# A change to a kernel

A Trainium2 kernel in Tile for eight cores. Each change is traced through the code before it is run; then its result is given, and at the end why.

## The inputs

From the reference program:

~~~python
kernel_name = 'mk_xattn_ffn_d1_seqx_r4_b8bc81'
~~~

The reference program's inputs, by name, type and shape, before any split over the cores:

~~~text
x: bfloat16 [8, 112, 1024]
ctx_4096: bfloat16 [8, 375, 1024]
L0_xattn_Wq: bfloat16 [1024, 4096]
L0_xattn_Wk: bfloat16 [1024, 512]
L0_xattn_Wv: bfloat16 [1024, 512]
L0_xattn_Wo: bfloat16 [4096, 1024]
L0_ffn_gate_w: bfloat16 [1024, 8]
L0_ffn_up_w: bfloat16 [1024, 2048]
L0_ffn_down_w: bfloat16 [2048, 1024]
L0_ffn_fc1_w: bfloat16 [1024, 512]
L0_ffn_fc2_w: bfloat16 [512, 1024]
L0_ffn_expert_w: bfloat16 [512, 512]
L0_ffn_ln_gamma: bfloat16 [1024]
L0_ffn_ln_beta: bfloat16 [1024]
~~~

## The kernel

This version passes the check below.

~~~python
import contextlib
import ml_dtypes
import numpy as np
import concourse.bass as bass
import concourse.tile as tile
from concourse import mybir
from concourse.libnrt import (
    PhysicalAddress,
    TRN2_NUM_CORES_PER_NODE,
    get_dma_mask_from_physical,
    logical_to_physical_core_id,
)
from concourse.kernels.custom_comms.operand import DstId, remote_transfer
BF = mybir.dt.bfloat16
F32 = mybir.dt.float32
ACTF = mybir.ActivationFunctionType
ALU = mybir.AluOpType
AX = mybir.AxisListType
D = 1024
NT = 112
NC_ = 375
KV = NT + NC_
KVP = 512
H2 = NT // 2
EPS = 1e-5
XPAD = 384
LAP = XPAD - NC_
CN = ((128, 128, 128, KV - XPAD), (128, 128, NC_ - 256, NT))
CS = ((0, 128, 256, XPAD), (0, 128, 256, NC_))
def input_shard_spec():
    pair = ("core_a", "core_b")
    return {
        "x": (pair, None, None),
        "ctx_4096": (pair, None, None),
        "L0_xattn_Wq": (None, "hbm"),
        "L0_xattn_Wk": (None, "hbm"),
        "L0_xattn_Wv": (None, "hbm"),
        "L0_xattn_Wo": ("hbm", None),
    }
def _arm_info(arm):
    rank = arm.logical % 8
    first = arm.logical - rank
    phys = [
        logical_to_physical_core_id(
            (first + r) % TRN2_NUM_CORES_PER_NODE, arm.node_id_4, trn_type="TRN2"
        )
        for r in range(8)
    ]
    return rank, phys
def _engines(ps, pd, n=16):
    mask = get_dma_mask_from_physical(ps, pd)
    mine = [e for e in range(16) if mask >> e & 1][:n]
    return sum(1 << e for e in mine), len(mine)
def kernel(tc, ins, outs):
    nc = tc.nc
    x_in, ctx_in = ins["x"], ins["ctx_4096"]
    wq_in, wk_in, wv_in, wo_in = (ins["L0_xattn_" + n] for n in ("Wq", "Wk", "Wv", "Wo"))
    f = {n: ins["L0_ffn_" + n] for n in ("gate_w", "up_w", "down_w", "fc1_w", "fc2_w", "expert_w", "ln_gamma", "ln_beta")}
    out = outs[0]
    ET = mybir.EngineType
    ident_d = nc.inline_tensor(np.eye(128).astype(ml_dtypes.bfloat16), name="ident_table")
    nc.scalar.preload_act_table_set("natural_log_exp_and_others")
    with (
        tc.sbuf_pool(name="w", bufs=1) as wp,
        tc.sbuf_pool(name="work", bufs=2) as sp,
        tc.psum_pool(name="psc", bufs=2) as p_sc,
        tc.psum_pool(name="ppt", bufs=2) as p_pt,
        tc.psum_pool(name="pav", bufs=1) as p_av,
        tc.psum_pool(name="pmm", bufs=3) as p_mm,
        tc.tile_pool(name="dram", bufs=1, space=bass.MemoryType.DRAM) as dp,
    ):
        def pers(name, shape, dt=BF, tag=None):
            return wp.tile(shape, dt, name=name, tag=tag or name)
        ident = pers("ident", [128, 128])
        ones = pers("ones", [128, 128])
        onesm = pers("onesm", [128, 128])
        xin = pers("xin", [NT, 2, D])
        wkv = pers("wkv", [128, 2, 8, 256], tag="WKV")
        wk, wv = wkv[:, 0], wkv[:, 1]
        wq = [pers("wq0", [128, 8, 1024], tag="W1"), pers("wq1", [128, 8, 1024], tag="W2")]
        wo = [pers("wo0", [128, 16, 512]), pers("wo1", [128, 16, 512])]
        up = [pers("up0", [128, 8, 1024]), pers("up1", [128, 8, 1024])]
        hTb = [pers("hT0", [128, 8, XPAD], tag="HT0"), pers("hT1", [128, 8, XPAD])]
        ctxs = [(0, 128), (128, 128), (256, NC_ - 256)]
        hT = [[h[:, :, o + a:o + a + n] for a, n in ctxs] for h, o in zip(hTb, (0, LAP))]
        xT = pers("xT", [128, 8, 2, NT])
        q0 = pers("q0", [128, 2, 8, NT])
        q1 = pers("q1", [128, 2, 2, 8, H2])
        kT = [pers("kT_0", [128, 2, KV]), pers("kT_1", [128, 2, KV])]
        v = [pers("v_0", [128, 4, 256]), pers("v_1", [128, 4, 256])]
        a0 = pers("a0", [128, 16, NT])
        a1 = pers("a1", [128, 2, 2, 8, H2])
        part = [pers(f"part{t}", [128, 8, H2]) for t in range(2)]
        recv = [pers(f"recv{t}", [128, 8, H2]) for t in range(2)]
        own0 = pers("own0", [128, 8, H2], F32)
        probs = [pers(f"probs{i}", [128, KVP]) for i in range(6)]
        gamma = pers("gamma", [H2, D])
        beta = pers("beta", [H2, D])
        epst = pers("epst", [128, 1], F32)
        gate = pers("gate", [128, 8, 8])
        exw = pers("exw", [128, 4, 512])
        HALVES, WHOLE = [slice(0, 512), slice(512, D)], [slice(0, D)]
        groups = [(0, 0, H2, WHOLE), (1, 0, H2, HALVES)]
        gath = [[dp.tile([8, g[2], p.stop - p.start], BF, name=f"gath{i}{j}") for j, p in enumerate(g[3])]
                for i, g in enumerate(groups)]
        dma = nc.sync.dma_start
        wkr = wk_in.rearrange("(k p) n -> p k n", p=128)
        adma = nc.scalar.dma_start
        rows = ctx_in.rearrange("b s d -> (b s) d")
        def ctx_load(c):
            nc.sync.dma_start_transpose(out=hTb[0][:, :, c * 128:(c + 1) * 128], in_=rows[c * 128:(c + 1) * 128, :])
        ctx_load(0)
        adma(out=wk, in_=wkr)
        pid = nc.sync.partition_id()
        own = (pid & 1) * H2
        oth = H2 - own
        dma(out=xin[0:H2], in_=x_in[:, bass.ds(oth, H2), :].rearrange("b s d -> s b d"))
        dma(out=xin[H2:NT], in_=x_in[:, bass.ds(own, H2), :].rearrange("b s d -> s b d"))
        ctx_load(1)
        ctx_load(2)
        dma(out=ident[:], in_=ident_d[:])
        dma(out=wv, in_=wv_in.rearrange("(k p) n -> p k n", p=128))
        pid_a = nc.scalar.partition_id()
        wqv = wq_in.rearrange("(k p) n -> p k n", p=128)
        for i in range(4):
            dma(out=wq[0][:, :, i * 256:(i + 1) * 256], in_=wqv[:, :, i * 256:(i + 1) * 256])
        nc.sync.dma_start_transpose(out=hTb[1][:], in_=rows[2 * NC_ - XPAD:2 * NC_, :])
        nc.vector.memset(probs[0][:], 0.0)
        nc.gpsimd.memset(epst[:], EPS)
        nc.gpsimd.memset(ones[:], 1.0)
        nc.gpsimd.memset(onesm[:], 1.0 / D)
        for t in probs[1:]:
            nc.gpsimd.memset(t[:, KV:KVP], 0.0)
        mm = nc.tensor.matmul
        def rstd_of(mv, n):
            rstd = sp.tile([n, 1], F32, name="rstd", tag="rstd")
            nc.scalar.activation(rstd[:], mv[:, 1:2], ACTF.Ln, bias=epst[0:n], scale=1.0)
            nc.scalar.activation(rstd[:], rstd[:], ACTF.Exp, scale=-0.5)
            return rstd
        def aggr(st, n):
            mv = sp.tile([n, 2], F32, name="mv", tag="mv")
            nc.vector.bn_aggr(mv[:], st[:].rearrange("p a b -> p (a b)"))
            return mv
        xn, ln1 = [], {}
        def ln1_stats(b):
            st = sp.tile([NT, 2, 6], F32, name="st", tag="bnst")
            for i in range(2):
                nc.vector.bn_stats(st[:, i, :], xin[:, b, i * 512:(i + 1) * 512])
            ln1[b] = aggr(st, NT)
        def ln1_stats_act(b):
            junk = sp.tile([NT, D], BF, name="junk", tag="xn", bufs=3)
            sums = sp.tile([NT, 2], F32, name="sums", tag="sums")
            nc.scalar.activation(junk[:], xin[:, b, :], ACTF.Copy, accum_out=sums[:, 0:1])
            nc.scalar.activation(junk[:], xin[:, b, :], ACTF.Square, accum_out=sums[:, 1:2])
            mv = sp.tile([NT, 2], F32, name="mv", tag="mv")
            sq = sp.tile([NT, 1], F32, name="msq", tag="msq")
            nc.vector.tensor_scalar(mv[:], sums[:], 1.0 / D, None, op0=ALU.mult)
            nc.vector.tensor_tensor(sq[:], mv[:, 0:1], mv[:, 0:1], op=ALU.mult)
            nc.vector.tensor_tensor(mv[:, 1:2], mv[:, 1:2], sq[:], op=ALU.subtract)
            nc.vector.tensor_scalar(mv[:, 1:2], mv[:, 1:2], 0.0, None, op0=ALU.max)
            ln1[b] = mv
        def ln1_norm(b):
            mv = ln1[b]
            rstd = rstd_of(mv, NT)
            t = sp.tile([NT, D], BF, name=f"xn{b}", tag="xn", bufs=3)
            nc.vector.tensor_scalar(t[:], xin[:, b, :], mv[:, 0:1], rstd[:], op0=ALU.subtract, op1=ALU.mult)
            xn.append(t)
        evac_turn = [0]
        early = [True]
        def evac(dst, src):
            evac_turn[0] ^= 1
            if evac_turn[0] or early[0]:
                nc.scalar.copy(dst, src)
            else:
                nc.vector.tensor_copy(dst, src)
        def x_transpose(b):
            def go():
                ps = p_mm.tile([128, 8, 128], BF, name="tps", tag="mm")
                for k in range(8):
                    nc.tensor.transpose(ps[:, k, 0:NT], xn[b][:, k * 128:(k + 1) * 128], ident[0:NT, 0:NT])
                if b == 0:
                    nc.vector.tensor_copy(xT[:, :, b, :], ps[:, :, 0:NT])
                    nc.vector.tensor_copy(hTb[0][:, :, NC_:XPAD], ps[:, :, 0:LAP])
                else:
                    nc.scalar.copy(xT[:, :, b, :], ps[:, :, 0:NT])
            return go
        def k_ctx(b, c):
            def go():
                ps = p_mm.tile([128, 2, 128], F32, name="kps", tag="mm")
                n = ctxs[c][1]
                for h in range(2):
                    for k in range(8):
                        mm(ps[:, h, 0:n], wk[:, k, h * 128:(h + 1) * 128], hT[b][c][:, k, :], start=(k == 0), stop=(k == 7))
                evac(kT[b][:, :, c * 128:c * 128 + n], ps[:, :, 0:n])
            return go
        def k_x(h):
            def go():
                ps = p_mm.tile([128, 2, NT], F32, name="kxps", tag="mm")
                for k in range(8):
                    mm(ps[:].rearrange("p b n -> p (b n)"), wk[:, k, h * 128:(h + 1) * 128],
                       xT[:, k].rearrange("p b n -> p (b n)"), start=(k == 0), stop=(k == 7))
                nc.vector.tensor_copy(kT[0][:, h, NC_:KV], ps[:, 0, :])
                nc.scalar.copy(kT[1][:, h, NC_:KV], ps[:, 1, :])
            return go
        def v_proj(b, c):
            def go():
                ps = p_mm.tile([128, 512], F32, name="vps", tag="mm")
                n = CN[b][c]
                for k in range(8):
                    if c == 3:
                        lhs = xT[:, k, b, NT - n:NT]
                    elif b == 0:
                        lhs = hTb[0][:, k, c * 128:(c + 1) * 128]
                    else:
                        lhs = hT[b][c][:, k, :]
                    mm(ps[0:n, 0:256], lhs, wv[:, k, :], start=(k == 0), stop=(k == 7))
                evac(v[b][0:n, c, :], ps[0:n, 0:256])
            return go
        SC = float(1.0 / np.sqrt(128.0))
        def q_proj(kv, g):
            def go():
                ps = p_mm.tile([128, 2, 2, NT], F32, name="qps", tag="mm")
                for i in range(2):
                    for k in range(8):
                        mm(ps[:, i].rearrange("p b n -> p (b n)"), wq[kv][:, k, (g + i) * 128:(g + i + 1) * 128],
                           xT[:, k].rearrange("p b n -> p (b n)"), start=(k == 0), stop=(k == 7))
                nc.vector.tensor_scalar(q0[:, kv, g:g + 2, :], ps[:, :, 0, :], SC, None, op0=ALU.mult)
                nc.scalar.mul(
                    q1[:, kv, :, g:g + 2, :].rearrange("p t g n -> p g t n"),
                    ps[:, :, 1, :].rearrange("p g (t n) -> p g t n", t=2), SC)
            return go
        def q_early(g):
            def go():
                ps = p_mm.tile([128, 2, 168], F32, name="qps", tag="mm")
                for i in range(2):
                    for k in range(8):
                        mm(ps[:, i], wq[1][:, k, (g + i) * 128:(g + i + 1) * 128],
                           xT[:, k].rearrange("p b n -> p (b n)")[:, 0:168], start=(k == 0), stop=(k == 7))
                nc.vector.tensor_scalar(q0[:, 1, g:g + 2, :], ps[:, :, 0:NT], SC, None, op0=ALU.mult)
                nc.scalar.mul(q1[:, 1, 0, g:g + 2, :], ps[:, :, NT:168], SC)
            return go
        def q_late(g):
            def go():
                ps = p_mm.tile([128, 4, H2], F32, name="qps", tag="mm")
                for i in range(4):
                    for k in range(8):
                        mm(ps[:, i], wq[1][:, k, (g + i) * 128:(g + i + 1) * 128], xT[:, k, 1, H2:NT],
                           start=(k == 0), stop=(k == 7))
                nc.scalar.mul(q1[:, 1, 1, g:g + 4, :], ps[:], SC)
            return go
        chunks = []
        for kv in range(2):
            qf = q0[:, kv].rearrange("p g n -> p (g n)")
            af = a0[:, kv * 8:(kv + 1) * 8, :].rearrange("p g n -> p (g n)")
            for j in range(7):
                chunks.append((0, kv, 128, qf[:, j * 128:(j + 1) * 128], af[:, j * 128:(j + 1) * 128]))
        for js in (range(4), range(4, 7)):
            for kv in range(2):
                qf = q1[:, kv].rearrange("p t g n -> p (t g n)")
                af = a1[:, kv].rearrange("p t g n -> p (t g n)")
                for j in js:
                    chunks.append((1, kv, 128, qf[:, j * 128:(j + 1) * 128], af[:, j * 128:(j + 1) * 128]))
        NCH = len(chunks)
        state, sums_of = {}, {}
        def stage_s(i):
            b, kv, m, q, _ = chunks[i]
            ps = p_sc.tile([128, 512], F32, name="sps", tag="sc")
            mm(ps[0:m, 0:KV], q, kT[b][:, kv, :], start=True, stop=True)
            nm = sp.tile([128, 1], F32, name="nm", tag="nm", bufs=4)
            nc.vector.tensor_reduce(nm[0:m], ps[0:m, 0:KV], axis=AX.X, op=ALU.max, negate=True)
            pr = probs[i % 6]
            rs = sp.tile([128, 1], F32, name="rs", tag="rs", bufs=4)
            nc.scalar.activation(pr[0:m, 0:KV], ps[0:m, 0:KV], ACTF.Exp, bias=nm[0:m], scale=1.0, accum_out=rs[0:m])
            ri = sp.tile([128, 1], F32, name="ri", tag="ri", bufs=4)
            nc.vector.reciprocal(ri[0:m], rs[0:m])
            sums_of[i] = ri
            if b == 0:
                nc.vector.tensor_scalar(pr[:, 0:KV], pr[:, 0:KV], ri[:], None, op0=ALU.mult)
                pt = sp.tile([128, 4, 128], BF, name="ptd", tag="ptd", bufs=5)
                nc.sync.dma_start_transpose(out=pt[:], in_=pr[:])
                state[i] = pt
                return
            dg = sp.tile([128, 128], BF, name="dg", tag="dg", bufs=4)
            nc.vector.tensor_scalar(dg[0:m, 0:m], ident[0:m, 0:m], ri[0:m], None, op0=ALU.mult)
            state[i] = (pr, dg)
        def stage_t(i):
            b, kv, m, _, _ = chunks[i]
            pr, dg = state.pop(i)
            ps = p_pt.tile([128, 4, 128], F32, name="ptps", tag="pt")
            for c in range(4):
                mm(ps[:, c, 0:m], pr[0:m, CS[b][c]:CS[b][c] + 128], dg[0:m, 0:m], start=True, stop=True)
            pt = sp.tile([128, 4, 128], BF, name="pt", tag="pt", bufs=3)
            nc.scalar.copy(pt[:, :, 0:m], ps[:, :, 0:m])
            state[i] = pt
        def stage_v(i):
            b, kv, m, _, dst = chunks[i]
            pt = state.pop(i)
            pl, tg = (p_pt, "pt") if b == 0 else (p_av, "av")
            ps = pl.tile([128, 128], F32, name="avps", tag=tg)
            for c in range(4):
                n = CN[b][c]
                mm(ps[:, 0:m], v[b][0:n, c, kv * 128:(kv + 1) * 128], pt[0:n, c, 0:m], start=(c == 0), stop=(c == 3))
            if b == 0:
                nc.scalar.copy(dst, ps[:, 0:m])
            else:
                nc.vector.tensor_copy(dst, ps[:, 0:m])
        wo_t = {}
        def wo_both(c):
            def go():
                if c % 4 == 0:
                    wo_t[0] = p_mm.tile([128, 4, NT], F32, name="wops", tag="mm")
                ps = wo_t[0]
                for h in range(16):
                    mm(ps[:, c % 4, :], wo[c // 4][:, h, (c % 4) * 128:(c % 4 + 1) * 128], a0[:, h, :],
                       start=(h == 0), stop=False, skip_group_check=True)
                mm(ps[:, c % 4, H2:NT], xin[:, 0, c * 128:(c + 1) * 128], ident[0:NT, H2:NT],
                   start=False, stop=True, skip_group_check=True)
                if c % 4 == 3:
                    nc.vector.tensor_copy(part[0][:, c - 3:c + 1, :], ps[:, :, 0:H2])
                    nc.scalar.copy(own0[:, c - 3:c + 1, :], ps[:, :, H2:NT])
            return go
        def wo_peer(c):
            def go():
                if c == 0:
                    wo_t[1] = p_mm.tile([128, 8, H2], F32, name="wop", tag="mm")
                ps = wo_t[1]
                for h in range(16):
                    mm(ps[:, c, :], wo[c // 4][:, h, (c % 4) * 128:(c % 4 + 1) * 128], a1[:, h // 8, 0, h % 8, :],
                       start=(h == 0), stop=(h == 15))
                if c == 7:
                    evac(part[1][:], ps[:])
            return go
        ffn = {0: {}, 1: {}}
        ffw = {}
        def wo_own(c):
            def go():
                if c == 0:
                    wo_t[2] = p_mm.tile([128, 8, H2], F32, name="woo", tag="mm")
                ps = wo_t[2]
                for h in range(16):
                    mm(ps[:, c, :], wo[c // 4][:, h, (c % 4) * 128:(c % 4 + 1) * 128], a1[:, h // 8, 1, h % 8, :],
                       start=(h == 0), stop=False)
                mm(ps[:, c, :], xin[:, 1, c * 128:(c + 1) * 128], ident[0:NT, H2:NT], start=False, stop=True)
                if c == 7:
                    S = ffn[1]
                    S["x2"] = sp.tile([128, 8, H2], BF, name="x2", tag="x2")
                    S["sq"] = sp.tile([128, 8, H2], BF, name="sq", tag="sq")
                    nc.vector.tensor_tensor(S["x2"][:], ps[:], recv[1][:], op=ALU.add)
                    nc.vector.tensor_tensor(S["sq"][:], S["x2"][:], S["x2"][:], op=ALU.mult)
            return go
        def x2_first():
            S = ffn[0]
            S["x2"] = sp.tile([128, 8, H2], BF, name="x2", tag="x2")
            S["sq"] = sp.tile([128, 8, H2], BF, name="sq", tag="sq")
            nc.gpsimd.tensor_tensor(S["x2"][:], own0[:], recv[0][:], op=ALU.add)
            nc.vector.tensor_tensor(S["sq"][:], S["x2"][:], S["x2"][:], op=ALU.mult)
        def ln2(t):
            S = ffn[t]
            def go():
                ps = p_mm.tile([128, 2, H2], F32, name="lnps", tag="mm")
                for i, s in enumerate((S["x2"], S["sq"])):
                    for k in range(8):
                        mm(ps[:, i, :], onesm[:], s[:, k, :], start=(k == 0), stop=(k == 7))
                mean = sp.tile([128, H2], F32, name="mean", tag="mean")
                var = sp.tile([128, H2], F32, name="var", tag="var")
                yc = sp.tile([128, 8, H2], F32, name="yc", tag="yc", bufs=1)
                nc.vector.tensor_copy(mean[:], ps[:, 0, :])
                nc.vector.tensor_tensor(var[:], mean[:], mean[:], op=ALU.mult)
                nc.vector.tensor_tensor(var[:], ps[:, 1, :], var[:], op=ALU.subtract)
                nc.vector.tensor_scalar(var[:], var[:], 0.0, None, op0=ALU.max)
                nc.scalar.activation(var[:], var[:], ACTF.Ln, bias=epst[:], scale=1.0)
                nc.scalar.activation(var[:], var[:], ACTF.Exp, scale=-0.5)
                nc.vector.tensor_tensor(yc[:], S["x2"][:], mean[:].unsqueeze(1).to_broadcast([128, 8, H2]), op=ALU.subtract)
                S["yT"] = sp.tile([128, 8, H2], BF, name="yT", tag="yT")
                nc.vector.tensor_tensor(S["yT"][:], yc[:], var[:].unsqueeze(1).to_broadcast([128, 8, H2]), op=ALU.mult)
            return go
        tail = [{} for _ in groups]
        def x2_rows(gi):
            t, lo, n, _ = groups[gi]
            G = tail[gi]
            def unit(i):
                def go():
                    if "xb" not in G:
                        G["xb"] = sp.tile([n, D], BF, name="xb", tag="xn", bufs=3)
                    ps = p_sc.tile([n, 512], F32, name="x2ps", tag="sc")
                    for c in range(4):
                        mm(ps[:, c * 128:(c + 1) * 128], ffn[t]["x2"][:, i * 4 + c, lo:lo + n], ident[:], start=True, stop=True)
                    nc.vector.tensor_tensor(G["xb"][:, HALVES[i]], ps[:], beta[0:n, HALVES[i]], op=ALU.add)
                return go
            return [unit(i) for i in range(2)]
        def ffn_units(t):
            S = ffn[t]
            def gate_u():
                ps = p_mm.tile([H2, 8], F32, name="gps", tag="mm")
                for k in range(8):
                    mm(ps[:], S["yT"][:, k, :], gate[:, k, :], start=(k == 0), stop=(k == 7))
                top = sp.tile([H2, 8], F32, name="top", tag="top")
                nc.vector.max(top[:], ps[:])
                rw = sp.tile([H2, 1], F32, name="rw", tag="rw")
                nc.vector.tensor_tensor(rw[:], top[:, 0:1], top[:, 1:2], op=ALU.add)
                dg = sp.tile([H2, H2], BF, name="rwd", tag="rwd")
                nc.vector.tensor_scalar(dg[:], ident[0:H2, 0:H2], rw[:], None, op0=ALU.mult)
                S["dg"] = dg
            def fc1_u():
                ps = p_mm.tile([128, 4, H2], F32, name="f1ps", tag="mm")
                for m in range(4):
                    for k in range(8):
                        mm(ps[:, m, :], ffw["fc1"][:, k, m * 128:(m + 1) * 128], S["yT"][:, k, :], start=(k == 0), stop=(k == 7))
                z = sp.tile([128, 4, H2], BF, name="z", tag="z")
                nc.scalar.copy(z[:], ps[:])
                S["z"] = z
            hid = S["hid"] = sp.tile([128, 16, H2], BF, name="hid", tag="hid")
            def up_u(j):
                def go():
                    ps = p_mm.tile([128, 4, H2], F32, name="ups", tag="mm")
                    for m in range(4):
                        for k in range(8):
                            lo = (j % 2) * 512 + m * 128
                            mm(ps[:, m, :], up[j // 2][:, k, lo:lo + 128], S["yT"][:, k, :],
                               start=(k == 0), stop=(k == 7))
                    r = sp.tile([128, 4, H2], BF, name="relu", tag="relu")
                    nc.scalar.activation(r[:], ps[:], ACTF.Relu)
                    nc.vector.tensor_tensor(hid[:, j * 4:(j + 1) * 4, :], r[:], r[:], op=ALU.mult)
                return go
            def bc_u():
                ps = p_mm.tile([128, H2], F32, name="bcps", tag="mm")
                mm(ps[:], ones[0:H2, :], S["dg"][:], start=True, stop=True)
                bc = sp.tile([128, H2], F32, name="bc", tag="bc")
                nc.vector.tensor_copy(bc[:], ps[:])
                S["bc"] = bc
            def ex_u():
                ps = p_mm.tile([128, 4, H2], F32, name="exps", tag="mm")
                for m in range(4):
                    for k in range(4):
                        mm(ps[:, m, :], exw[:, k, m * 128:(m + 1) * 128], S["z"][:, k, :], start=(k == 0), stop=(k == 3))
                e = sp.tile([128, 4, H2], BF, name="ex", tag="ex")
                nc.vector.tensor_tensor(e[:], ps[:], S["bc"][:].unsqueeze(1).to_broadcast([128, 4, H2]), op=ALU.mult)
                S["ex"] = e
            return dict(gate=gate_u, fc1=fc1_u, up=[up_u(j) for j in range(4)], bc=bc_u, ex=ex_u)
        def tail_units(gi):
            t, lo, n, _ = groups[gi]
            S, G = ffn[t], tail[gi]
            last = gi == len(groups) - 1
            pool, tag = (p_sc, "sc") if gi == 1 else (p_pt, "pt")
            def down_u(c):
                def go():
                    q = c // 2
                    if c % 2 == 0 or last and c == 7:
                        G["dps"] = p_mm.tile([128, 2, n], F32, name="dps", tag="mm")
                    ps = G["dps"]
                    for i in range(16):
                        mm(ps[:, c % 2, :], ffw[f"down{c // 4}"][:, i, (c % 4) * 128:(c % 4 + 1) * 128], S["hid"][:, i, lo:lo + n],
                           start=(i == 0), stop=False)
                    for i in range(4):
                        mm(ps[:, c % 2, :], ffw["fc2"][:, i, c * 128:(c + 1) * 128], S["ex"][:, i, lo:lo + n], start=False, stop=(i == 3))
                    if last and c >= 6:
                        if c == 6:
                            G["sT", q] = sp.tile([128, 2, n], BF, name="sT", tag="sT", bufs=4)
                            nc.scalar.copy(G["sT", q][:, 0, :], ps[:, 0, :])
                        else:
                            nc.vector.tensor_copy(G["sT", q][:, 1, :], ps[:, 1, :])
                    elif c % 2:
                        sT = sp.tile([128, 2, n], BF, name="sT", tag="sT", bufs=4)
                        nc.scalar.copy(sT[:], ps[:])
                        G["sT", q] = sT
                return go
            if last:
                where = [(0, 512), (512, 384), (896, 128)]
            else:
                where = [(0, 512), (512, 512)]
            def back_u(j):
                c0, w = where[j]
                def go():
                    if j == 0:
                        G["st"] = sp.tile([n, len(where), 6], F32, name="fst", tag=f"fst{gi}")
                    pl, tg = (p_av, "av") if last and j == 2 else (pool, tag)
                    ps = G["fin", j] = pl.tile([n, 512], F32, name="finps", tag=tg)
                    for c in range(c0 // 128, (c0 + w) // 128):
                        mm(ps[:, c * 128 - c0:(c + 1) * 128 - c0], G["sT", c // 2][:, c % 2, :], ident[:], start=True, stop=True)
                    nc.vector.bn_stats(G["st"][:, j, :], ps[:, 0:w])
                return go
            def fin_u():
                mv = aggr(G["st"], n)
                rstd = rstd_of(mv, n)
                nmr = sp.tile([n, 1], F32, name="nmr", tag="nmr")
                u = sp.tile([n, D], BF, name="u", tag="nrm")
                r = G["res"] = sp.tile([n, D], BF, name="res", tag="res")
                if last:
                    lo, hi = HALVES
                    ngm = sp.tile([n, 1], F32, name="ngm", tag="ngm")
                    nc.vector.tensor_scalar(ngm[:], mv[:, 0:1], -1.0, None, op0=ALU.mult)
                    nc.vector.scalar_tensor_tensor(u[:, lo], G["fin", 0][:], mv[:, 0:1], gamma[0:n, lo], op0=ALU.subtract, op1=ALU.mult)
                    nc.scalar.activation(nmr[:], ngm[:], ACTF.Identity, scale=rstd[:])
                    for j in (1, 2):
                        c0, w = where[j]
                        nc.scalar.activation(u[:, c0:c0 + w], G["fin", j][:, 0:w], ACTF.Identity, bias=nmr[:], scale=rstd[:])
                    nc.vector.tensor_scalar(u[:, lo], u[:, lo], rstd[:], None, op0=ALU.mult)
                    nc.vector.tensor_tensor(r[:, lo], u[:, lo], G["xb"][:, lo], op=ALU.add)
                    nc.vector.tensor_tensor(u[:, hi], u[:, hi], gamma[0:n, hi], op=ALU.mult)
                    nc.vector.tensor_tensor(r[:, hi], u[:, hi], G["xb"][:, hi], op=ALU.add)
                else:
                    nc.vector.scalar_tensor_tensor(nmr[:], mv[:, 0:1], -1.0, rstd[:], op0=ALU.mult, op1=ALU.mult)
                    for i, h in enumerate(HALVES):
                        nc.scalar.activation(u[:, h], G["fin", i][:], ACTF.Identity, bias=nmr[:], scale=rstd[:])
                    for i, h in enumerate(HALVES):
                        e = nc.vector if i else nc.gpsimd
                        e.tensor_tensor(u[:, h], u[:, h], gamma[0:n, h], op=ALU.mult)
                        e.tensor_tensor(r[:, h], u[:, h], G["xb"][:, h], op=ALU.add)
            return [down_u(c) for c in range(8)], [back_u(j) for j in range(len(where))], fin_u
        GROUPS = [list(range(8))]
        POOL = [mybir.EngineType.Pool]
        NARMS = 4 * TRN2_NUM_CORES_PER_NODE
        coll = contextlib.ExitStack()
        cc = []
        def open_collective():
            cc.append(coll.enter_context(tc.collective(
                replica_groups=GROUPS, shared_outs=[r[:] for r in recv] + [g[:] for gt in gath for g in gt], sems=6)))
        def send_peer(t):
            tcc = cc[0]
            for arm in tc.SwitchCoreId(POOL, n=NARMS):
                rank, phys = _arm_info(arm)
                pd = phys[rank ^ 1]
                mask, n = _engines(phys[rank], pd)
                pa = PhysicalAddress.from_phys(pd)
                tcc.remote_dma_fused([remote_transfer(
                    dst_ids=[DstId(rid=arm.pa.rid, pnc=pa.pnc)], dma_engine_mask=mask,
                    remote_sem=tcc.sems[t].sem, src=part[t][:].rearrange("p a b -> p (a b)"),
                    dst=recv[t][:].rearrange("p a b -> p (a b)"))])
                tcc.wait_inc(tcc.sems[t], n, acquire=[recv[t][:]])
        def send_out(gi):
            tcc = cc[0]
            t, lo, n, pieces = groups[gi]
            res = tail[gi]["res"]
            for arm in tc.SwitchCoreId(POOL, n=NARMS):
                rank, phys = _arm_info(arm)
                for i, p in enumerate(pieces):
                    sem = tcc.sems[2 + gi + i]
                    if rank == 0:
                        total = sum(_engines(phys[r], phys[0])[1] for r in range(1, 8))
                        tcc.wait_inc(sem, total, acquire=[gath[gi][i][:]])
                    else:
                        mask, ne = _engines(phys[rank], phys[0])
                        pa = PhysicalAddress.from_phys(phys[0])
                        tcc.remote_dma_fused([remote_transfer(
                            dst_ids=[DstId(rid=arm.pa.rid, pnc=pa.pnc)], dma_engine_mask=mask,
                            remote_sem=sem.sem, src=res[:, p], dst=gath[gi][i][rank, :, :])])
            nc.sync.dma_start(out=out[t, lo:lo + n, :], in_=res[:])
            ov = out[:].rearrange("(k b) s d -> b k s d", b=2)
            for i, p in enumerate(pieces):
                gv = gath[gi][i][:].rearrange("(k h) s d -> h k s d", h=2)
                nc.sync.dma_start(out=ov[t, :, H2 + lo:H2 + lo + n, p], in_=gv[1], cond=(pid == 0))
                if gi == 0:
                    nc.sync.dma_start(out=ov[t, 1:4, lo:lo + n, p], in_=gv[0, 1:4], cond=(pid == 0))
                else:
                    nc.scalar.dma_start(out=ov[t, 1:4, lo:lo + n, p], in_=gv[0, 1:4], cond=(pid_a == 0))
        with tc.manual_schedule(engines={ET.PE, ET.Activation, ET.DVE, ET.SP}):
            wps = p_mm.tile([128, 512], F32, name="wps", tag="mm")
            def warm(n):
                for _ in range(n):
                    mm(wps[:], probs[0][:, 0:128], probs[0][:], start=True, stop=True)
            warm(10)
            ln1_stats(0)
            k_ctx(0, 0)()
            ln1_stats_act(1)
            ln1_norm(0)
            ln1_norm(1)
            warm(3)
            k_ctx(0, 1)()
            k_ctx(0, 2)()
            v_proj(0, 0)()
            x_transpose(0)()
            x_transpose(1)()
            v_proj(0, 1)()
            pieces = []
            def later(tile_, rows_, cols, src):
                def go(after=None):
                    t, view = tile_(), src()
                    dst = t[:, rows_, cols]
                    if after is not None:
                        nc.vector.tensor_copy(dst[0:1, 0, 0:1], after)
                    dma(out=dst, in_=view)
                pieces.append(go)
            def made(name, shape, tag):
                if name not in ffw:
                    ffw[name] = pers(name, shape, tag=tag)
                return ffw[name]
            def weight(tile_, src, nk, step, col0, ncol):
                for k in range(0, nk, step):
                    later(tile_, slice(k, k + step), slice(0, ncol),
                          lambda k=k: src.rearrange("(k p) n -> p k n", p=128)[:, k:k + step, col0:col0 + ncol])
            for i in range(4):
                later(lambda: wq[1], slice(0, 8), slice(i * 256, (i + 1) * 256),
                      lambda i=i: wqv[:, :, 1024 + i * 256:1024 + (i + 1) * 256])
            for i in range(2):
                weight(lambda i=i: wo[i], wo_in, 16, 2, i * 512, 512)
            weight(lambda: made("fc1", [128, 8, 512], "HT0"), f["fc1_w"], 8, 4, 0, 512)
            weight(lambda: gate, f["gate_w"], 8, 8, 0, 8)
            for i in range(2):
                weight(lambda i=i: up[i], f["up_w"], 8, 2, i * 1024, 1024)
            weight(lambda: exw, f["expert_w"], 4, 4, 0, 512)
            weight(lambda: made("down0", [128, 16, 512], "W1"), f["down_w"], 16, 4, 0, 512)
            weight(lambda: made("fc2", [128, 4, 1024], "WKV"), f["fc2_w"], 4, 2, 0, 1024)
            for i in range(2):
                later(lambda: made("down1", [128, 16, 512], "W2"), slice(0, 16), slice(i * 256, (i + 1) * 256),
                      lambda i=i: f["down_w"].rearrange("(k p) n -> p k n", p=128)[:, :, 512 + i * 256:768 + i * 256])
            for p in pieces[:4]:
                p()
            del pieces[:4]
            early[0] = False
            for h in range(2):
                k_x(h)()
            v_proj(0, 2)()
            v_proj(0, 3)()
            for g in range(0, 4, 2):
                q_proj(0, g)()
        with tc.manual_schedule(engines={ET.PE, ET.SP}):
            B0 = 14
            fills = {i: [] for i in range(NCH + 3)}
            def spread(units, lo, hi):
                n = hi - lo
                for j, u in enumerate(units):
                    fills[lo + j * n // len(units)].append(u)
            f0 = ffn_units(0)
            f1 = ffn_units(1)
            spread([q_proj(0, 4), q_proj(0, 6), q_early(0), k_ctx(1, 0), q_early(2), k_ctx(1, 1), q_early(4), k_ctx(1, 2),
                    q_early(6)] + [v_proj(1, c) for c in range(4)], 0, 18)
            spread([wo_both(c) for c in range(8)], 19, 23)
            fills[18] += [q_late(0)]
            fills[23] += [q_late(4)]
            spread([wo_peer(c) for c in range(8)], 25, 29)
            fills[27] += [ln2(0)]
            fills[29] += [f0["fc1"], f0["gate"]]
            fills[30] += [f0["up"][0], f0["up"][1], f0["bc"]]
            for s in range(NCH + 3):
                if s < NCH:
                    stage_s(s)
                fl = fills[s]
                for u in fl[:len(fl) // 2]:
                    u()
                if B0 <= s - 2 < NCH:
                    stage_t(s - 2)
                for u in fl[len(fl) // 2:]:
                    u()
                if 0 <= s - 5 < B0:
                    stage_v(s - 5)
                if B0 <= s - 3 < NCH:
                    stage_v(s - 3)
                if s < B0:
                    pieces.pop(0)()
                elif s < NCH:
                    for _ in range(2 if s % 4 == 2 else 1):
                        pieces.pop(0)(sums_of[s][0:1])
                elif s == NCH:
                    for p in pieces:
                        p()
                if s == 24:
                    dma(out=gamma[:], in_=f["ln_gamma"][:].unsqueeze(0).to_broadcast([H2, D]))
                    dma(out=beta[:], in_=f["ln_beta"][:].unsqueeze(0).to_broadcast([H2, D]))
                if s == 18:
                    settled = sp.tile([128, 1], BF, name="settled", tag="settled", bufs=1)
                    nc.gpsimd.tensor_copy(settled[:], a0[:, 15, NT - 1:NT])
                    open_collective()
                if s == 22:
                    send_peer(0)
                    x2_first()
                if s == 28:
                    send_peer(1)
            for u in (f0["ex"], f0["up"][2], f0["up"][3]):
                u()
            for c in range(4):
                wo_own(c)()
        with tc.manual_schedule(engines={ET.PE}):
            for c in range(4, 8):
                wo_own(c)()
            dn, bk, fin = tail_units(0)
            dn[0]()
            dn[1]()
            ln2(1)()
            for c in range(2, 6):
                dn[c]()
            bk[0]()
            for u in x2_rows(0):
                u()
            f1["gate"]()
            f1["fc1"]()
            f1["up"][0]()
            dn[6]()
            dn[7]()
            f1["bc"]()
            f1["ex"]()
            bk[1]()
            f1["up"][1]()
            f1["up"][2]()
            f1["up"][3]()
            for u in x2_rows(1):
                u()
            dn, bk, fin1 = tail_units(1)
            dn[0]()
            fin()
            send_out(0)
            for c in range(1, 5):
                dn[c]()
            bk[0]()
            dn[5]()
            dn[6]()
            dn[7]()
            bk[1]()
            bk[2]()
            fin1()
            send_out(1)
            coll.close()
~~~

## The check

Each version is built for the chip and then run in the instruction-level simulator with its race detector on. The run must end, and the outputs must be finite and agree with the reference within bounds. A version can fail by a data race, a semaphore race, a deadlock, NaN or inf, wrong values, a read of memory that it has not written, or a refusal by the build. The simulator fills memory that was never written with NaN and refuses most reads of bytes that still belong to an earlier tile. Tile gives a tile its slot at its first write; tiles of one tag take their slots in the order in which the code first writes them, while other ready work may be reordered; a deadlock over slots is found when the kernel is built.

## Change 1, to the kernel above

~~~diff
--- before.py
+++ after.py
@@ -25,8 +25,8 @@
 EPS = 1e-5
 XPAD = 384
 LAP = XPAD - NC_
-CN = ((128, 128, 128, KV - XPAD), (128, 128, NC_ - 256, NT))
-CS = ((0, 128, 256, XPAD), (0, 128, 256, NC_))
+CN = (128, 128, 128, KV - XPAD)
+NDT = 22
 def input_shard_spec():
     pair = ("core_a", "core_b")
     return {
@@ -80,7 +80,7 @@
         wq = [pers("wq0", [128, 8, 1024], tag="W1"), pers("wq1", [128, 8, 1024], tag="W2")]
         wo = [pers("wo0", [128, 16, 512]), pers("wo1", [128, 16, 512])]
         up = [pers("up0", [128, 8, 1024]), pers("up1", [128, 8, 1024])]
-        hTb = [pers("hT0", [128, 8, XPAD], tag="HT0"), pers("hT1", [128, 8, XPAD])]
+        hTb = [pers("hT0", [128, 8, XPAD], tag="HT0"), pers("hT1", [128, 8, XPAD + 16])]
         ctxs = [(0, 128), (128, 128), (256, NC_ - 256)]
         hT = [[h[:, :, o + a:o + a + n] for a, n in ctxs] for h, o in zip(hTb, (0, LAP))]
         xT = pers("xT", [128, 8, 2, NT])
@@ -124,7 +124,7 @@
         wqv = wq_in.rearrange("(k p) n -> p k n", p=128)
         for i in range(4):
             dma(out=wq[0][:, :, i * 256:(i + 1) * 256], in_=wqv[:, :, i * 256:(i + 1) * 256])
-        nc.sync.dma_start_transpose(out=hTb[1][:], in_=rows[2 * NC_ - XPAD:2 * NC_, :])
+        nc.sync.dma_start_transpose(out=hTb[1][:, :, 0:XPAD], in_=rows[2 * NC_ - XPAD:2 * NC_, :])
         nc.vector.memset(probs[0][:], 0.0)
         nc.gpsimd.memset(epst[:], EPS)
         nc.gpsimd.memset(ones[:], 1.0)
@@ -183,6 +183,7 @@
                     nc.vector.tensor_copy(hTb[0][:, :, NC_:XPAD], ps[:, :, 0:LAP])
                 else:
                     nc.scalar.copy(xT[:, :, b, :], ps[:, :, 0:NT])
+                    nc.scalar.copy(hTb[1][:, :, XPAD:XPAD + LAP], ps[:, :, 0:LAP])
             return go
         def k_ctx(b, c):
             def go():
@@ -205,14 +206,12 @@
         def v_proj(b, c):
             def go():
                 ps = p_mm.tile([128, 512], F32, name="vps", tag="mm")
-                n = CN[b][c]
+                n = CN[c]
                 for k in range(8):
                     if c == 3:
                         lhs = xT[:, k, b, NT - n:NT]
-                    elif b == 0:
-                        lhs = hTb[0][:, k, c * 128:(c + 1) * 128]
                     else:
-                        lhs = hT[b][c][:, k, :]
+                        lhs = hTb[b][:, k, b * LAP + c * 128:b * LAP + (c + 1) * 128]
                     mm(ps[0:n, 0:256], lhs, wv[:, k, :], start=(k == 0), stop=(k == 7))
                 evac(v[b][0:n, c, :], ps[0:n, 0:256])
             return go
@@ -274,7 +273,7 @@
             ri = sp.tile([128, 1], F32, name="ri", tag="ri", bufs=4)
             nc.vector.reciprocal(ri[0:m], rs[0:m])
             sums_of[i] = ri
-            if b == 0:
+            if i < NDT:
                 nc.vector.tensor_scalar(pr[:, 0:KV], pr[:, 0:KV], ri[:], None, op0=ALU.mult)
                 pt = sp.tile([128, 4, 128], BF, name="ptd", tag="ptd", bufs=5)
                 nc.sync.dma_start_transpose(out=pt[:], in_=pr[:])
@@ -288,19 +287,19 @@
             pr, dg = state.pop(i)
             ps = p_pt.tile([128, 4, 128], F32, name="ptps", tag="pt")
             for c in range(4):
-                mm(ps[:, c, 0:m], pr[0:m, CS[b][c]:CS[b][c] + 128], dg[0:m, 0:m], start=True, stop=True)
+                mm(ps[:, c, 0:m], pr[0:m, c * 128:(c + 1) * 128], dg[0:m, 0:m], start=True, stop=True)
             pt = sp.tile([128, 4, 128], BF, name="pt", tag="pt", bufs=3)
             nc.scalar.copy(pt[:, :, 0:m], ps[:, :, 0:m])
             state[i] = pt
         def stage_v(i):
             b, kv, m, _, dst = chunks[i]
             pt = state.pop(i)
-            pl, tg = (p_pt, "pt") if b == 0 else (p_av, "av")
+            pl, tg = (p_pt, "pt") if i < NDT - 2 else (p_av, "av")
             ps = pl.tile([128, 128], F32, name="avps", tag=tg)
             for c in range(4):
-                n = CN[b][c]
+                n = CN[c]
                 mm(ps[:, 0:m], v[b][0:n, c, kv * 128:(kv + 1) * 128], pt[0:n, c, 0:m], start=(c == 0), stop=(c == 3))
-            if b == 0:
+            if i < NDT:
                 nc.scalar.copy(dst, ps[:, 0:m])
             else:
                 nc.vector.tensor_copy(dst, ps[:, 0:m])
@@ -624,74 +623,72 @@
             f1 = ffn_units(1)
             spread([q_proj(0, 4), q_proj(0, 6), q_early(0), k_ctx(1, 0), q_early(2), k_ctx(1, 1), q_early(4), k_ctx(1, 2),
                     q_early(6)] + [v_proj(1, c) for c in range(4)], 0, 18)
-            spread([wo_both(c) for c in range(8)], 19, 23)
             fills[18] += [q_late(0)]
-            fills[23] += [q_late(4)]
-            spread([wo_peer(c) for c in range(8)], 25, 29)
-            fills[27] += [ln2(0)]
-            fills[29] += [f0["fc1"], f0["gate"]]
-            fills[30] += [f0["up"][0], f0["up"][1], f0["bc"]]
+            spread([wo_both(c) for c in range(5)] + [q_late(4)] + [wo_both(c) for c in range(5, 8)], 19, 26)
+            spread([wo_peer(c) for c in range(8)], 27, 31)
             for s in range(NCH + 3):
                 if s < NCH:
                     stage_s(s)
                 fl = fills[s]
                 for u in fl[:len(fl) // 2]:
                     u()
-                if B0 <= s - 2 < NCH:
+                if NDT <= s - 2 < NCH:
                     stage_t(s - 2)
                 for u in fl[len(fl) // 2:]:
                     u()
-                if 0 <= s - 5 < B0:
+                if 0 <= s - 5 < NDT:
                     stage_v(s - 5)
-                if B0 <= s - 3 < NCH:
+                if NDT <= s - 3 < NCH:
                     stage_v(s - 3)
                 if s < B0:
                     pieces.pop(0)()
+                elif s < NDT:
+                    if s % 3:
+                        pieces.pop(0)(sums_of[s][0:1])
                 elif s < NCH:
-                    for _ in range(2 if s % 4 == 2 else 1):
-                        pieces.pop(0)(sums_of[s][0:1])
-                elif s == NCH:
-                    for p in pieces:
-                        p()
+                    pieces.pop(0)(sums_of[s][0:1])
                 if s == 24:
                     dma(out=gamma[:], in_=f["ln_gamma"][:].unsqueeze(0).to_broadcast([H2, D]))
                     dma(out=beta[:], in_=f["ln_beta"][:].unsqueeze(0).to_broadcast([H2, D]))
-                if s == 18:
+                if s == NDT + 4:
                     settled = sp.tile([128, 1], BF, name="settled", tag="settled", bufs=1)
-                    nc.gpsimd.tensor_copy(settled[:], a0[:, 15, NT - 1:NT])
+                    nc.gpsimd.tensor_copy(settled[:], a1[:, 1, 1, 1, 15:16])
                     open_collective()
-                if s == 22:
                     send_peer(0)
                     x2_first()
-                if s == 28:
-                    send_peer(1)
-            for u in (f0["ex"], f0["up"][2], f0["up"][3]):
+            send_peer(1)
+        with tc.manual_schedule(engines={ET.PE}):
+            for c in range(8):
+                wo_own(c)()
+            ln2(0)()
+            for p in pieces:
+                p(ffn[1]["x2"][0:1, 0, 0:1])
+            f0["fc1"]()
+            f0["gate"]()
+            f0["up"][0]()
+            f0["up"][1]()
+            ln2(1)()
+            for u in (f0["bc"], f0["ex"], f0["up"][2], f0["up"][3]):
                 u()
-            for c in range(4):
-                wo_own(c)()
-        with tc.manual_schedule(engines={ET.PE}):
-            for c in range(4, 8):
-                wo_own(c)()
             dn, bk, fin = tail_units(0)
             dn[0]()
             dn[1]()
-            ln2(1)()
-            for c in range(2, 6):
-                dn[c]()
-            bk[0]()
-            for u in x2_rows(0):
-                u()
             f1["gate"]()
             f1["fc1"]()
             f1["up"][0]()
-            dn[6]()
-            dn[7]()
+            dn[2]()
+            dn[3]()
             f1["bc"]()
             f1["ex"]()
-            bk[1]()
             f1["up"][1]()
+            bk[0]()
             f1["up"][2]()
             f1["up"][3]()
+            for u in x2_rows(0):
+                u()
+            for c in range(4, 8):
+                dn[c]()
+            bk[1]()
             for u in x2_rows(1):
                 u()
             dn, bk, fin1 = tail_units(1)
~~~

### Trace

1. The diff, hunk by hunk.
 - `CN` becomes one tuple (128,128,128,103), `CS` goes, and `NDT = 22` appears.
 - `hT1` widens from 384 to 400 columns; its transposing load writes columns 0:384.
 - `x_transpose(1)` gains a ScalarE copy into `hTb[1][:, :, 384:393]`.
 - `v_proj` slices `hTb[b]` at `b * LAP + c * 128`.
 - `stage_s` and `stage_v` switch on `i < NDT` (`stage_v` picks its pool on `i < NDT - 2`), and `stage_t` slices at c*128; tags `ptd`, `pt`, `av` and the `probs` columns are affected.
 - Loop fills, weight pieces, the `settled` copy, the collective and both `send_peer` calls move.
 - The final PE block is reordered, with the leftover pieces tied to `ffn[1]["x2"]`.

2. Is the new layout of batch 1 consistent? `hTb[1]` holds context in columns 9..383 (375 columns), and the new copy puts x rows 0..8 in 384..392. `v_proj(1,2)` reads 9+256=265 up to 392, all written. `v_proj(1,3)` takes `xT[:, k, 1, 9:112]`, 103 rows. Together that is 375+9+103 = 487 = KV, in the order of `kT_1`. The copy is in `x_transpose(1)`, coded before the main loop, while `v_proj(1,2)` comes around step 15. Columns 393..399 are never read.

3. Is the load into the wider tile legal? The row pitch is 400*2 = 800 bytes, which is 25*32, so every block starts 32-byte aligned as the Trainium skill asks of the X-bar transpose. It has 384 source rows, a multiple of 16, and bf16 data. The growth is 8*16*2 = 256 bytes per partition. The ScalarE copy reads PSUM and writes SBUF, which that engine may do.

4. Are the probability columns right? `stage_t` slices c*128, so chunk 3 covers 384..511. Columns 487..511 were zeroed by `nc.gpsimd.memset(t[:, KV:KVP], 0.0)` and by the whole-tile memset of `probs[0]`. `stage_v` uses n=103 of them, matching `v[1][0:103, 3]`. No unwritten byte is touched there.

5. Slots of `ptd` (5 buffers): at step s the transpose of chunk s needs the slot of chunk s-5, freed by `stage_v(s - 5)` in that same step. That PE work needs only the earlier transpose, and no PE instruction before it waits on transpose s. For s=21 the releasing reader is chunk 16, whose transpose was queued at step 16. There is no cycle.

6. `pt` and `av`: step 24 runs t(22), v(19) on `pt`; step 25 t(23), v(20), v(22); step 26 t(24), v(21), v(23); step 27 t(25), v(24); step 28 t(26), v(25); step 30 v(27). Chunks 20 onward share the one `av` bank, each evacuated by ACT or DVE, which are not held to code order here. The PE order can drain.

7. Fills: nine units over 19..26 land on 19,19,20,21,22,22,23,24,25. So `wo_both(7)` is at 25 and `q_late(4)` at 22, ahead of `stage_s(26)`, which is the first to need q1 kv=1, t=1, g≥4. `wo_peer` lands on 27..30; it needs a1 with t=0, columns 0..447, from chunks 14..21, the last at `stage_v(21)` in step 26. `wo_both(0)` at 19 follows `stage_v(13)` at 18. All producers precede their readers.

8. Pieces: 36 remain after the first four. Steps 0..13 take 14; steps 14,16,17,19,20 take 5; steps 22..27 take 6; 11 remain for the last block. `wo1` completes at step 16, `fc1` at 19 and `gate` at 20. The leftovers (two of `up1`, `exw`, `down0`, `fc2`, `down1`) are coded before `f0["up"]` and `f0["ex"]`, and `x2` of batch 1 exists once `wo_own(7)` has run. Names and writers agree.

9. The moved `settled` read: at `s == NDT + 4`, step 26, `nc.gpsimd.tensor_copy(settled[:], a1[:, 1, 1, 1, 15:16])`. Who has written those bytes? The shape is `[128, 2, 2, 8, H2]`, with H2=56. Flattened as "(t g n)" within kv=1, the column is 1*448 + 1*56 + 15 = 519. The chunk of kv=1, j=3 writes 384..511, whose last element is t=1, g=1, n=7. Column 519 lies in j=4, 512..639.

10. Which chunk is that? Batch 1 order: 14..17 are kv0 j0..3; 18..21 are kv1 j0..3; 22..24 are kv0 j4..6; 25..27 are kv1 j4..6. So column 519 is written by chunk 25, by `nc.vector.tensor_copy(dst, ps[:, 0:m])` in `stage_v(25)`, called at s-3=25, that is step 28. The read is traced at step 26, two trips earlier.

11. Could some other line write it first, or could the scheduler move it later? `a1` has its own tag, and only the chunk destinations write it; there is no memset. Dependencies follow program order, so a read traced before a write becomes a write-after-read: chunk 25's evacuation waits for the read, never the reverse. On every schedule column 519 is unwritten when GpSimd reads it. The old line read `a0[:, 15, NT - 1:NT]`, column 895 of kv=1, written by chunk 13 at step 18 ahead of the copy; this one has no such writer.

12. The read also does not wait for chunk 21's transpose. Tile is described as serializing transposes against remote sends, so that is secondary. The value of `settled` feeds nothing, hence no wrong output arises from it.

13. The tail: `bk[0]` follows dn[0..3], covering `sT` 0 and 1; `bk[1]` follows dn[4..7]. `fin` tiles of group 0 hold two `pt` banks, those of group 1 two `sc` and one `av`. `x2` has two buffers for two tiles. Pool sends before it waits in each `send_peer`. None of these stalls.

14. Weighing: layout, slots, fills and tail hold. The one certain fault is the GpSimd read of a1 column 519 before its only writer. A read of never-written SBUF is forecast as the first failure; the NaN it picks up is the same event, and it reaches no output.

Verdict before the run: it reads memory that it has not written, or goes out of bounds (chance of passing: 10 in 100).

### Result

The version read memory that it had not written, or went out of bounds.

~~~text
concourse.bass_interp.WorkerFailure: Worker process crashed during simulation: 1 (exit code 1), 2 (exit code 1), 3 (exit code 1), 4 (exit code 1), 5 (exit code 1), 6 (exit code 1), 7 (exit code 1), 8 (exit code 1)
Worker 1 raised RuntimeError: Attempt to read data for sbuf tensor a1_136 (id: 27) accessed memory that's uninitialized
(The other workers' errors are in this exception's `raised`, and on stderr.)
~~~

## Trying a fix

Steps 9 to 11 found this fault. The message's sbuf tensor `a1_136` is `a1`, and the read is the `settled` copy of column 519, which only chunk 25 writes, two trips later. A repair must read chunk 21's bytes: its last column, 511, is n=7.

~~~diff
--- before.py
+++ after.py
@@ -653,5 +653,5 @@
                 if s == NDT + 4:
                     settled = sp.tile([128, 1], BF, name="settled", tag="settled", bufs=1)
-                    nc.gpsimd.tensor_copy(settled[:], a1[:, 1, 1, 1, 15:16])
+                    nc.gpsimd.tensor_copy(settled[:], a1[:, 1, 1, 1, 7:8])
                     open_collective()
                     send_peer(0)
~~~

Column 511 is written by the ScalarE copy of `stage_v(21)`, coded in step 26 before the read, so the copy waits for it. Sizes and slots stay as they are. The remaining risk is a fault that the crash hid in the later sends, the reordered tail or the leftover pieces; the counts of pieces, banks and buffers there come out right, so passing is likely. Chance of passing: 87 in 100.

The patched version passed the check.

The run confirms that this one index was the fault the simulator stopped on, and no second fault showed behind it; the patched version was not run on a chip. It is a cure: the copy again waits for real data, and the change keeps all its parts. It takes nothing of the change back. Any other column from 384 to 511 of kv = 1 would have served as well. The "must" of the try is too wide: any column written before the read would have removed the uninitialized read, though one that an earlier chunk wrote would not have waited for chunk 21.

## Why change 1 failed

The rule, from the code and the simulator's message, is that a read depends only on writes traced before it. Before the change the `settled` copy read `a0[:, 15, NT - 1:NT]`, which `stage_v(13)` writes earlier in the same trip, so GpSimd had a real write to wait for.

On a chip the garbage value feeds nothing. The Trainium skill says crossbar transposes in flight with remote writes can hang; whether Tile's own serialization suffices here was not run on a chip.

The trace in hindsight. Steps 9 to 11 decided it, and they recount correctly.

Step 13 is false in "Pool sends before it waits in each `send_peer`": `tcc.wait_inc` there only declares a count and holds no engine; the later reader of `recv` waits. Its no-stall finding is unaffected.

Step 12 dismissed the missing wait for chunk 21's transpose by a general statement about Tile; the first run does not test it, since it stopped at the read. The patched version, one index away, shows that the layout, slots, fills, pieces and tail of steps 2 to 8 and 13 pass the check together.

To carry over. When a dummy read used as an ordering point is moved to another tensor, flatten its index, find the chunk that writes that element, and check that this write is traced before the read.
